# A change to a kernel

A Trainium2 kernel in raw Bass. Each change is traced through the code before it is run; then its result is given, and at the end why.

## The inputs

From the reference program:

~~~python
kernel_name = 'mk_gps_d1_gnn_r32_99d6c5'
~~~

The reference program's inputs, by name, type and shape:

~~~text
x: float32 [3125, 256]
src: int32 [53125]
dst: int32 [53125]
L0_gnn_W: float32 [256, 256]
L0_gnn_a_src: float32 [8, 32]
L0_gnn_a_dst: float32 [8, 32]
L0_mix_Wqkv: float32 [768, 256]
L0_mix_bqkv: float32 [768]
L0_mix_Wproj: float32 [256, 256]
L0_mix_bproj: float32 [256]
L0_mix_temperature: float32 [1, 8, 1, 1]
L0_ffn_W1: float32 [256, 1024]
L0_ffn_b1: float32 [1024]
L0_ffn_Wg: float32 [1024, 8]
L0_ffn_bg: float32 [8]
L0_ffn_Wd: float32 [8, 1024, 256]
L0_ffn_bd: float32 [8, 256]
~~~

## The kernel

This version passes the check below. Parts that the changes do not touch are left out, as marked.

~~~python
import concourse.bass as bass
from concourse import mybir
from contextlib import ExitStack
F32, BF16, I32 = mybir.dt.float32, mybir.dt.bfloat16, mybir.dt.int32
ALU, ACT, AX = mybir.AluOpType, mybir.ActivationFunctionType, mybir.AxisListType
ds = bass.ds
N, C, H, D = 3125, 256, 8, 32
P, T = 125, 25
E = 2 * 25000 + N
EP = 128
ET = -(-E // EP)
SLOTS = 8
# ... lines 13 to 15 left out
XW = C + H
ROW = 3 * XW
NACC = N + EP
HID, NE = 1024, 8
ST = (N + NE * 127) // 128
HROW = HID + C
# ... lines 22 to 26 left out
SCALE = float(D) ** 0.25
PRE = 8
class Stage:
    def __init__(self, sem, pre=PRE):
        self.sem, self.pre = sem, pre
# ... lines 32 to 35 left out
def build(nc, x, src, dst, dst0, W, a_src, WqkvT, bqkv, WprojT, bproj, temp, W1, b1, Wg, bg, Wd, bd, out,
          table, hidden):
    with ExitStack() as ctx:
# ... lines 39 to 56 left out
        def over(a, parts, off, dims):
            return bass.AP(a.tensor, a.offset + off, [[a.ap[0][0], parts], *dims])
        def at(a, t, lo=0, hi=None):
            hi = a.shape[-1] if hi is None else hi
            return a[:, ds(t, 1), lo:hi].rearrange("p o c -> p (o c)")
        ident = sb("ident", [128, 128])
        W_sb, slot_i, slot_hi, slot_lo, order_f, order_i, order_p = region(
            [("W_sb", [128, 2, XW], F32)],
# ... lines 65 to 77 left out
        dloc_set = sb("dloc_set", [128, ET])
        dloc_tile = sb("dloc_tile", [128, ET])
        span = sb("span", [128, 1])
        span_all = sb("span_all", [128, 1])
        span_i = sb("span_i", [128, 1], I32)
# ... lines 83 to 90 left out
        normeps = sb("normeps", [P, 2 * H])
# ... lines 92 to 105 left out
        hmax = sb("hmax", [P, H])
        hmaxall = sb("hmaxall", [P, H])
# ... lines 108 to 111 left out
        raw_all, kkx0, qkv, ss, ss2, nrm, rcp, rn, mixo = region(
            [("raw_all", [P, T, XW], F32)],
# ... lines 114 to 116 left out
        (tb_all, acc, wsum, hp, h0, h1, hT, dxn, dxs, gl,
         lg_all, ex, r_a, r_b, r_c, r_d, r_e, r_f, r_g, r_h, ev32, is_lo, is_hi, spread, hs0, hs1, hs2, hs3) = region(
            [("tb_all", [P, T, ROW], BF16)],
            [("acc", [128, 2, NACC], F32), ("wsum", [128, NACC], F32)],
            [("hp", [P, 2, HID], F32), ("h0", [P, HID], F32), ("h1", [P, HID], F32), ("hT", [128, 8, P], F32),
             ("dxn", [P, 2, C], F32), ("dxs", [128, 2, 2, P], F32), ("gl", [128, P], F32),
             ("lg_all", [P, T, NE], F32), ("ex", [P, T, NE], F32), ("r_a", [P, T, NE], F32), ("r_b", [P, T, NE], F32),
# ... lines 124 to 127 left out
        (xnT_all, W1_sb, b1_bc, bd_bc, TQ, nn, rnn, yT) = region(
            [("xnT_all", [128, 2, N], F32)],
            [("W1_sb", [128, 2, HID], F32), ("b1_bc", [P, HID], F32), ("bd_bc", [128, NE * C], F32),
# ... lines 131 to 156 left out
        hb = [h0, h1]
# ... lines 158 to 160 left out
        B = [bank(f"bank{i}") for i in range(8)]
        psG = [B[0], B[1]]
        psN = [B[5], B[6]]
        psH = [3, 0]
        names = []
        def sem(name):
            names.append(name)
            return ctx.enter_context(nc.semaphore(name))
        stages = []
        def stage(name, pre=PRE):
            s = Stage(sem(name), pre)
            stages.append(s)
# ... lines 173 to 179 stand in the diff
        hs_in = [sem(f"hs_in{b}") for b in range(4)]
        out_done = [sem(f"out_done{b}") for b in range(4)]
        dve_chain, pool_chain, kx_ready, kx_turned, r_shifted, r_chosen, r_counts, r_spread, r_ordered = (sem(s) for s in (
            "dve_chain", "pool_chain", "kx_ready", "kx_turned", "r_shifted", "r_chosen", "r_counts", "r_spread", "r_ordered"))
        consts, routed, acc_clear = sem("consts"), sem("routed"), sem("acc_clear")
        waited = {k: sem(f"waited_{k}") for k in ("act", "dve", "pool", "pe")}
        (a_xn, a_tr, a_xs, a_xnT, a_mm, a_raw, a_y, a_hi, a_r1, a_mid, a_lo) = (stage(s) for s in (
            "a_xn", "a_tr", "a_xs", "a_xnT", "a_mm", "a_raw", "a_y", "a_hi", "a_r1", "a_mid", "a_lo"))
        g_idx, g_oh, g_mm, g_acc = (stage(s) for s in ("g_idx", "g_oh", "g_mm", "g_acc"))
        g_do, g_dist = stage("g_do"), stage("g_dist")
        r_idx, r_oh, r_acc = stage("r_idx"), stage("r_oh"), stage("r_acc")
        r_mm = stage("r_mm", 12)
        (k_xs, k_mm, k_qkv, k_sq, k_ss, k_mx, k_nrm, k_rc, k_rn, k_kn, k_kkv, k_kc, k_acc) = (
            stage(s) for s in ("k_xs", "k_mm", "k_qkv", "k_sq", "k_ss", "k_mx", "k_nrm", "k_rc", "k_rn", "k_kn", "k_kkv",
                               "k_kc", "k_acc"))
        (q_qd, q_t, q_qq, q_s, q_qT, q_f0, q_f, q_p, q_T, q_tq, q_nr, q_nn, q_rn, q_yev, q_pm, q_mo) = (
            stage(s) for s in ("q_qd", "q_t", "q_qq", "q_s", "q_qT", "q_f0", "q_f", "q_p", "q_T", "q_tq", "q_nr", "q_nn",
                               "q_rn", "q_yev", "q_pm", "q_mo"))
# ... lines 198 to 207 stand in the diff
                body(i * 2 + 1, 1, i)
            body(T - 1, 0, T // 2)
        def skewed(e, front, back):
            front(0, 0, 0)
            with e.Fori(0, T // 2) as i:
                front(i * 2 + 1, 1, i)
                back(i * 2, 0, i)
                front(i * 2 + 2, 0, i + 1)
                back(i * 2 + 1, 1, i)
            back(T - 1, 0, T // 2)
        def pipeline(e, count, unroll, *bodies):
            lead = max(l for _, l in bodies)
# ... lines 220 to 239 left out
        def if_spread(e):
            return e.If(e.value_load(span_i[0:1, 0:1], min_val=0, max_val=N) > WIN - 1)
        def row_bc(a, n, parts):
            return bass.AP(a.tensor, a.offset, [[0, parts], [1, n]])
        block = ctx.enter_context(nc.Block())
        @block.sync
        def _(sp):
# ... lines 247 to 252 left out
            for s in stages:
                sp.sem_inc(s.sem, s.pre)
# ... lines 255 to 264 left out
            def table_out(t, b, i):
                sp.wait_ge(a_lo.sem, a_lo.done(t))
                sp.dma_start(table[ds(t * P, P), :], at(tb_all, t)).then_inc(tab_out, 16)
# ... lines 268 to 270 left out
            for c in range(5):
                sp.dma_start(mixo[:, 5 * c:5 * c + 5, :],
                             hidden[5 * c * P:5 * (c + 1) * P, HID:HROW].rearrange("(t p) c -> p t c", p=P)).then_inc(xb_in, 16)
            sp.wait_ge(k_mm.sem, k_mm.done(T - 1))
            sp.wait_ge(consts, 1)
            sp.dma_start(Wg_sb[:, :, 0:NE], Wg.rearrange("(k p) e -> p k e", p=128)).then_inc(late_in, 16)
            sp.dma_start(W1_sb[:, :, :], W1.rearrange("(k p) n -> p k n", p=128)).then_inc(late_in, 16)
            sp.dma_start(b1_bc[:, :], row_bc(b1, HID, P)).then_inc(late_in, 16)
            sp.dma_start(bd_bc[:, :], row_bc(bd, NE * C, 128)).then_inc(late_in, 16)
            sp.wait_ge(g_final, 1)
            sp.wait_ge(q_mo.sem, q_mo.done(T - 1))
            for e in range(NE):
                sp.dma_start(Wd_sb[:, :, e * C:(e + 1) * C], Wd[e].rearrange("(k p) c -> p k c", p=128)).then_inc(wd_in, 16)
            def x1_store(t, b, i):
                sp.wait_ge(c_x1.sem, c_x1.done(t))
                sp.dma_start(hidden[ds(t * P, P), HID:HROW], at(mixo, t)).then_inc(x1_out, 16)
# ... lines 287 to 294 stand in the diff
            sp.wait_ge(tab_out, 16 * T)
            def out_stored(s, b, i):
                sp.wait_ge(out_done[b], i * 16 + 16)
                sp.sem_inc(e_scd.sem, 1)
            pipeline(sp, ST, 4, (out_stored, 0))
        @block.gpsimd
        def _(pool):
            n = [0]
            def link(ins):
                n[0] += 1
                ins.then_inc(pool_chain, 1)
                pool.wait_ge(pool_chain, n[0])
            def gate():
                pool.sem_inc(waited["pool"], 1)
# ... lines 309 to 319 left out
            link(pool.memset(headmask[:, :], 0.0))
            for hq in range(4):
                link(pool.memset(headmask[D * hq:D * hq + D, D * hq:D * hq + D], 1.0))
            link(pool.tensor_copy(blockones[:, :], headmask[:, :]))
            link(pool.memset(rones[:, :], 1.0))
            link(pool.affine_select(out=rtri[:, :], in_=rones[:, :], compare_op=ALU.is_gt, fill=0.0, base=0,
                                    pattern=[[1, P]], channel_multiplier=-1))
            link(pool.memset(Wg_sb[:, :, :], 0.0))
            link(pool.memset(Mdiag[:, :, :], 0.0))
            pool.memset(Mlin[:, :, :], 0.0).then_inc(consts, 1)
            def keep_xnT(t, b, i):
                pool.wait_ge(a_xs.sem, a_xs.done(t))
# ... lines 332 to 339 stand in the diff
                pool.tensor_tensor(x_all[:, 5 * c:5 * c + 5, :], x_all[:, 5 * c:5 * c + 5, :],
                                   over(bproj_bc[:, :], P, 0, [[0, 5], [1, C]]), ALU.add).then_inc(xb_made, 1)
# ... lines 342 to 349 stand in the diff
            def gather(u, b, i):
                pool.wait_ge(g_mm.sem, g_mm.ago(u, 2))
                gate()
                pool.tensor_copy(iidx[:, b, :], src_sb[:, ds(u * SLOTS, SLOTS)]).then_inc(g_idx.sem, 1)
                pool.wait_ge(g_idx.sem, g_idx.done(u))
                gate()
                for j in range(SLOTS):
                    pool.indirect_dma_start(out=rows[:, b, j, :], out_offset=None, in_=table,
                                            in_offset=bass.IndirectOffsetOnAxis(ap=iidx[:, b, j:j + 1], axis=0)
                                            ).then_inc(rows_in[b], 16)
            pipeline(pool, SETS, 2, (gather, 0))
            def regather(u, b, i):
                pool.wait_ge(r_mm.sem, u * SLOTS + (r_mm.pre - SLOTS))
                gate()
                pool.tensor_copy(iidx[:, b, :], src_sb[:, ds(u * SLOTS, SLOTS)]).then_inc(r_idx.sem, 1)
                pool.wait_ge(r_idx.sem, r_idx.done(u))
                gate()
                for j in range(SLOTS):
# ... lines 368 to 374 stand in the diff
            pool.wait_ge(d_hout.sem, d_hout.done(T - 1))
            pool.wait_ge(x1_out, 16 * T)
            pool.wait_ge(routed, 1)
            def fetch(s, b, i):
                pool.wait_ge(e_o.sem, e_o.ago(s, 4))
                pool.wait_ge(e_scd.sem, e_scd.ago(s, 8))
                gate()
                pool.tensor_copy(ix[:, b:b + 1], order_i[:, ds(s, 1)]).then_inc(e_ix.sem, 1)
                pool.wait_ge(e_ix.sem, e_ix.done(s))
                gate()
                pool.indirect_dma_start(out=hsb[b % 4][:, :], out_offset=None, in_=hidden,
                                        in_offset=bass.IndirectOffsetOnAxis(ap=ix[:, b:b + 1], axis=0),
                                        bounds_check=N - 1, oob_is_err=False).then_inc(hs_in[b % 4], 16)
            def put(s, b, i):
                pool.wait_ge(e_o.sem, e_o.done(s))
                gate()
                pool.indirect_dma_start(out=out, out_offset=bass.IndirectOffsetOnAxis(ap=ix[:, b:b + 1], axis=0),
# ... lines 392 to 395 left out
        def _(act):
            def gate():
                act.sem_inc(waited["act"], 1)
            act.wait_ge(stats_v, 1)
            act.activation(rstd[:, :], var[:, :], ACT.Sqrt).then_inc(stats_s, 1)
            def keep(t, b, i):
                act.wait_ge(a_tr.sem, a_tr.done(t))
                act.wait_ge(a_mm.sem, a_mm.ago(t, 2))
                act.wait_ge(a_xnT.sem, a_xnT.ago(t, 2))
                act.activation(xs[:, b, :, :], over(B[2 + b][:, :], 128, 0, [[P, 2], [1, P]]), ACT.Copy).then_inc(a_xs.sem, 1)
            def raw(t, b, i):
                act.wait_ge(a_mm.sem, a_mm.done(t))
# ... lines 408 to 415 stand in the diff
                act.activation(at(tb_all, t, 0, C), yw[:, b, :], ACT.Copy).then_inc(a_hi.sem, 1)
            def part_mid(t, b, i):
                act.wait_ge(a_r1.sem, a_r1.done(t))
                gate()
                act.activation(at(tb_all, t, C, 2 * C), y1[:, b, :], ACT.Copy).then_inc(a_mid.sem, 1)
            pipeline(act, T, 4, (part_hi, 1), (part_mid, 0))
            def k_stage(t, b, i):
                act.wait_ge(k_mm.sem, k_mm.ago(t, 2))
                gate()
                act.activation(kxs[:, b, :, :], xnT_all[:, :, ds(t * P, P)], ACT.Copy).then_inc(k_xs.sem, 1)
            def k_norm(t, b, i):
                act.wait_ge(k_qkv.sem, k_qkv.done(t))
# ... lines 428 to 433 left out
                act.wait_ge(k_kn.sem, k_kn.done(t))
                act.wait_ge(k_acc.sem, k_acc.ago(t, 2))
                act.activation(kkx[b][:, :, KW:KW + D], kd[:, :, 0:D], ACT.Copy)
                act.activation(over(kc[:, b, :], P, 0, [[D, H], [1, D]]), kd[:, :, 0:D], ACT.Copy).then_inc(k_kc.sem, 1)
            def k_onehot(u, b, i):
                act.wait_ge(g_mm.sem, g_mm.ago(u, 2))
                act.wait_ge(g_oh.sem, g_oh.ago(u, 1))
                gate()
                act.activation(doff[:, :], dloc_set[:, ds(u * SLOTS, SLOTS)], ACT.Copy).then_inc(g_do.sem, 1)
                act.wait_ge(g_do.sem, g_do.done(u))
                for j in range(SLOTS):
                    ins = act.activation(onehot[:, b, j, 0:WIN], iota_bf[:, 0:WIN], ACT.Abs, bias=doff[:, j:j + 1], scale=-1.0)
# ... lines 446 to 452 stand in the diff
            act.wait_ge(a_xnT.sem, a_xnT.done(T - 1))
            def clear_sums(t, b, i):
                if isinstance(t, int) and t == 0:
# ... lines 456 to 462 stand in the diff
                gate()
                act.activation(qd[:, :, 0:D], over(at(q_all, t), P, 0, [[D, H], [1, D]]), ACT.Copy)
                act.activation(qd[:, :, D:48], over(at(q_all, t), P, 0, [[D, H], [1, 16]]), ACT.Copy)
                act.activation(qs[:, :], at(q_all, t), ACT.Copy).then_inc(q_qd.sem, 1)
            def q_turned(t, b, i):
                act.wait_ge(q_t.sem, q_t.done(t))
                act.wait_ge(q_p.sem, q_p.ago(t * 2, 3))
                act.wait_ge(q_tq.sem, q_tq.ago(t, 2))
                act.activation(qT[:, b, :, :], over(B[7][:, :], 128, 0, [[P, 2], [1, P]]), ACT.Copy).then_inc(q_qT.sem, 1)
                act.activation(F0[:, b, :, :], over(B[7][:, :], 128, 0, [[P, 2], [1, P]]), ACT.Square).then_inc(q_f0.sem, 1)
            def q_pairs(h):
                def evacuate(t, b, i):
# ... lines 475 to 483 left out
            def c_stage(t, b, i):
                act.wait_ge(c_mm.sem, c_mm.ago(t, 2))
                gate()
                act.activation(c_w[:, b, :], wsum[:, ds(t * P, P)], ACT.Copy)
                act.activation(c_acc[:, b, :, :], acc[:, :, ds(t * P, P)], ACT.Copy).then_inc(c_in1.sem, 1)
            pipeline(act, T, 2, (c_stage, 0))
            act.wait_ge(stats_v, 2)
            act.activation(rstd[:, :], var[:, :], ACT.Sqrt).then_inc(stats_s, 1)
# ... lines 492 to 495 left out
            def d_gelu(t, b, i):
                act.wait_ge(d_hout.sem, d_hout.ago(t, 2))
                act.wait_ge(d_ht.sem, d_ht.ago(t * 2, 3))
                for hf in range(2):
                    act.wait_ge(d_hb.sem, d_hb.done(t * 2 + hf))
                    act.activation(hb[b][:, 512 * hf:512 * hf + 512], hp[:, b, 512 * hf:512 * hf + 512],
                                   ACT.Gelu).then_inc(d_ge.sem, 1)
            def d_evac(t, b, i):
                act.wait_ge(d_ht.sem, d_ht.done(t * 2 + 1))
                act.wait_ge(d_lm.sem, d_lm.ago(t, 1))
                act.activation(hT[:, 4:8, :], over(B[6][:, :], 128, 0, [[P, 4], [1, P]]), ACT.Copy).then_inc(d_e1.sem, 1)
            def d_partial(t, b, i):
                act.wait_ge(d_lm.sem, d_lm.done(t))
                act.wait_ge(d_ls.sem, d_ls.ago(t, 1))
# ... lines 510 to 516 stand in the diff
                act.activation(hsT[:, b, 1, :], B[5 + 2 * b][:, :], ACT.Copy).then_inc(e_e1.sem, 1)
            pipeline(act, ST, 2, (e_evac, 0))
        @block.vector
        def _(dve):
            n = [0]
            def link(ins):
                n[0] += 1
                ins.then_inc(dve_chain, 1)
                dve.wait_ge(dve_chain, n[0])
            def gate():
                dve.sem_inc(waited["dve"], 1)
            def layer_norm_stats(k):
                def col(c):
# ... lines 530 to 532 left out
                link(dve.tensor_tensor(delta[:, :], col(1), col(4), ALU.subtract))
# ... lines 534 to 536 left out
                dve.tensor_scalar(var[:, :], var[:, :], LN_EPS, None, ALU.add).then_inc(stats_v, 1)
                dve.wait_ge(stats_s, k)
                link(dve.reciprocal(delta[:, :], rstd[:, :]))
                link(dve.tensor_copy(rstd[:, :], delta[:, :]))
                link(dve.scalar_tensor_tensor(nmr[:, :], mean[:, :], -0.5, rstd[:, :], ALU.mult, ALU.mult))
            def row_stats(c):
                dve.wait_ge(x_in[c], 16)
                for t in range(5 * c, 5 * c + 5):
                    dve.bn_stats(st_all[:, t, :], x_all[:, t, :])
            for c in range(3):
                row_stats(c)
            dve.wait_ge(w_in, 32)
            link(dve.tensor_tensor(wa_prod[:, :, :], W_sb[:, :, 0:C], over(asrc_bc[:, :], 128, 0, [[0, 2], [1, C]]), ALU.mult))
            for k in range(2):
                link(dve.tensor_reduce(W_sb[:, k, C:XW], over(wa_prod[:, :, :], 128, k * C, [[D, H], [1, D]]), AX.X, ALU.add))
            for c in range(3, 5):
# ... lines 553 to 559 stand in the diff
                                  ALU.mult, ALU.add).then_inc(a_xn.sem, 1)
            pairs(dve, normalise)
            dve.wait_ge(e_in, 64)
# ... lines 563 to 575 stand in the diff
            link(dve.tensor_copy(wp[1], w1[:, :, :]))
            link(dve.tensor_tensor(wp[2], w1[:, :, :], wp[1], ALU.subtract))
            def weigh(t, b, i):
                dve.wait_ge(a_hi.sem, a_hi.ago(t, 4))
                dve.wait_ge(a_r1.sem, a_r1.ago(t, 4))
                dve.tensor_tensor(over(yw[:, b, :], P, 0, [[D, H], [1, D]]),
                                  over(at(raw_all, t), P, 0, [[D, H], [1, D]]),
                                  over(at(raw_all, t), P, C, [[1, H], [0, D]]), ALU.mult).then_inc(a_y.sem, 1)
            def rest(t, b, i):
                dve.wait_ge(a_hi.sem, a_hi.done(t))
                dve.wait_ge(a_lo.sem, a_lo.ago(t, 4))
                dve.tensor_tensor(y1[:, b, :], yw[:, b, :], at(tb_all, t, 0, C), ALU.subtract).then_inc(a_r1.sem, 1)
            def low(t, b, i):
                dve.wait_ge(a_mid.sem, a_mid.done(t))
                dve.tensor_tensor(at(tb_all, t, 2 * C, 3 * C), y1[:, b, :], at(tb_all, t, C, 2 * C),
                                  ALU.subtract).then_inc(a_lo.sem, 1)
            pipeline(dve, T, 4, (weigh, 3), (rest, 2), (low, 0))
            dve.wait_ge(consts, 1)
            dve.tensor_reduce(partsum[:, :], over(ident[:, :], 128, 8, [[1, NE], [32, 4], [8, 3]]), AX.XY, ALU.add)
            dve.tensor_reduce(gatesum[:, :], over(ident[:, :], 128, 0, [[1, NE], [32, 4]]), AX.X, ALU.add)
            def g_onehot(u, b, i):
                dve.wait_ge(g_mm.sem, g_mm.ago(u, 2))
                dve.tensor_tensor(onehot[:, b, :, 0:WIN], over(iota_bf[:, :], 128, 0, [[0, SLOTS], [1, WIN]]),
                                  over(dloc_set[:, ds(u * SLOTS, SLOTS)], 128, 0, [[1, SLOTS], [0, WIN]]),
                                  ALU.is_equal).then_inc(g_oh.sem, 1)
            def g_add(u, b, i):
                first = dve.value_load(base_row[0:1, ds(u * SLOTS, 1)], min_val=0, max_val=N - 1)
                dve.wait_ge(g_mm.sem, g_mm.done(u))
                dve.wait_ge(g_acc.sem, g_acc.ago(u, 1))
                dve.tensor_tensor(acc[:, :, ds(first, WIN)], acc[:, :, ds(first, WIN)],
# ... lines 606 to 613 stand in the diff
            link(dve.memset(normfac[:, H:], SCALE))
# ... lines 615 to 621 stand in the diff
                    dve.memset(acc[:, :, :], 0.0).then_inc(acc_clear, 1)
                    dve.wait_ge(acc_clear, 2)
            def k_bias(t, b, i):
                dve.wait_ge(k_mm.sem, k_mm.done(t))
                dve.wait_ge(k_acc.sem, k_acc.ago(t, 2))
                dve.tensor_tensor(qkv[:, b, 0:512], B[2][0:P, :], bqkv_bc[:, 0:512], ALU.add)
                dve.tensor_tensor(qkv[:, b, 512:768], B[3][0:P, 0:C], bqkv_bc[:, 512:768], ALU.add).then_inc(k_qkv.sem, 1)
            def k_sums(t, b, i):
                dve.wait_ge(k_sq.sem, k_sq.done(t))
                dve.wait_ge(k_mx.sem, k_mx.ago(t, 1))
                dve.tensor_reduce(ss[:, :], sq[:, :].rearrange("p (a d) -> p a d", d=D), AX.X, ALU.add).then_inc(k_ss.sem, 1)
                dve.wait_ge(k_ss.sem, k_ss.done(t))
                dve.wait_ge(k_nrm.sem, k_nrm.ago(t, 1))
                dve.tensor_tensor(ss2[:, :], ss[:, :], normeps[:, :], ALU.max).then_inc(k_mx.sem, 1)
# ... lines 636 to 659 left out
            for g in range(2):
# ... lines 661 to 663 left out
                    srcA = over(accA[:, :], 128, dd * D, [[D, nd], [1, D]]) if dd < 16 else over(accC[:, :], 128, 66 * g, [[D, 1], [1, D]])
                    ins = dve.tensor_scalar(KV[:, g, dd:dd + nd, :], srcA, f, None, ALU.mult)
                ins.then_inc(kx_ready, 1)
                dve.tensor_scalar(KL[:, g, 0, :], accC[:, 66 * g + D:66 * g + 2 * D], SCALE ** 2 / N, None, ALU.mult)
                dve.tensor_scalar(vsum[:, g:g + 1], accC[:, 66 * g + 2 * D:66 * g + 2 * D + 1], SCALE ** 4 / N, None, ALU.mult)
                dve.tensor_scalar(ksum[:, g:g + 1], accC[:, 132 + 129 * g + 128:132 + 129 * g + 129], SCALE ** 2 / N, None, ALU.mult)
                link(dve.scalar_tensor_tensor(Mgram[:, g, :], accC[:, 132 + 129 * g:132 + 129 * g + 128], 0.5 / N,
                                              headmask[:, :], ALU.mult, ALU.mult))
                dve.transpose(KL[:, g, 2, :], KV[:, g, 0, :])
                link(dve.transpose(KL[:, g, 1, :], KL[:, g, 0, :]))
                for M, k in ((Mdiag, 2), (Mlin, 1)):
                    dve.tensor_tensor(over(M[:, g, :], 128, 0, [[D, 4], [1, D]]), over(KL[:, g, k, :], 128, 0, [[0, 4], [1, D]]),
                                      over(headmask[:, :], 128, 0, [[D, 4], [1, D]]), ALU.mult)
# ... lines 677 to 683 stand in the diff
                for g in range(2):
                    ins = dve.scalar_tensor_tensor(TQ[:, g, :], B[4][:, g * P:(g + 1) * P], ksum[:, g:g + 1],
                                                   qT[:, b, g, :], ALU.add, ALU.mult)
                ins.then_inc(q_tq.sem, 1)
            def q_features(hf):
                def multiply(t, b, i):
                    dve.wait_ge(q_qd.sem, q_qd.done(t))
                    dve.wait_ge(q_s.sem, q_s.ago(t * 8 + 4 * hf, 5))
                    dve.tensor_tensor(over(qq[:, :, :], P, 4 * hf * 16 * D, [[16 * D, 4], [D, 16], [1, D]]),
                                      over(qd[:, :, :], P, 4 * hf * 48, [[48, 4], [0, 16], [1, D]]),
                                      over(qd[:, :, :], P, 4 * hf * 48 + 1, [[48, 4], [1, 16], [1, D]]), ALU.mult).then_inc(q_qq.sem, 1)
                return multiply
            def q_divide(t, b, i):
                dve.wait_ge(q_nr.sem, q_nr.done(t))
                dve.wait_ge(q_rn.sem, q_rn.ago(t, 1))
                dve.tensor_scalar(nn[:, :, :], over(B[4][:, :], 128, 2 * P, [[P, 2], [1, P]]), SCALE ** 4, None,
# ... lines 700 to 718 left out
                     (beside_q(g_onehot), 2), (q_numerators, 1), (q_features(1), 2))
            def redo_onehot(m, j, i):
                dve.wait_ge(r_mm.sem, r_mm.ago(m, 4))
                dve.tensor_scalar(onehot[:, 0, j, :], iota_bf[:, :], dloc_tile[:, ds(m, 1)], None, ALU.is_equal).then_inc(r_oh.sem, 1)
            def redo_add(m, j, i):
                first = dve.value_load(base_row[0:1, ds(m, 1)], min_val=0, max_val=N - 1)
                dve.wait_ge(r_mm.sem, r_mm.done(m))
                dve.wait_ge(r_acc.sem, r_acc.ago(m, 1))
                dve.tensor_tensor(acc[:, :, ds(first, EP)], acc[:, :, ds(first, EP)],
                                  over(psG[j % 2][:, :], 128, 0, [[EP, 2], [1, EP]]), ALU.add)
                dve.tensor_tensor(wsum[0:32, ds(first, EP)], wsum[0:32, ds(first, EP)], psG[j % 2][0:32, 2 * EP:3 * EP],
                                  ALU.add).then_inc(r_acc.sem, 1)
# ... lines 731 to 738 stand in the diff
            def c_guard(t, b, i):
                dve.wait_ge(c_mm.sem, c_mm.done(t))
                dve.tensor_scalar(c_den[:, b, :], B[2 + b][0:P, C:C + H], 1e-16, None, ALU.add).then_inc(c_dn.sem, 1)
            def c_invert(t, b, i):
                dve.wait_ge(c_dn.sem, c_dn.done(t))
                dve.reciprocal(c_rcp[:, b, :], c_den[:, b, :]).then_inc(c_rc.sem, 1)
            def c_quotient(t, b, i):
                dve.wait_ge(c_rc.sem, c_rc.done(t))
                dve.tensor_tensor(over(c_out[:, b % 2, :], P, 0, [[D, H], [1, D]]), over(B[2 + b][:, :], P, 0, [[D, H], [1, D]]),
                                  over(c_rcp[:, b, :], P, 0, [[1, H], [0, D]]), ALU.mult).then_inc(c_q.sem, 1)
            def c_residual(t, b, i):
                dve.wait_ge(c_q.sem, c_q.done(t))
# ... lines 751 to 760 left out
            def d_norm(t, b, i):
                dve.wait_ge(d_tr.sem, d_tr.ago(t, 2))
                dve.tensor_scalar(dxn[:, b, :], at(mixo, t), rstd[:, ds(t, 1)], nmr[:, ds(t, 1)],
# ... lines 764 to 768 left out
                    dve.tensor_tensor(hp[:, b, 512 * hf:512 * hf + 512], B[psH[b] + hf][0:P, :],
                                      b1_bc[:, 512 * hf:512 * hf + 512], ALU.add).then_inc(d_hb.sem, 1)
                return add
            def d_evac(t, b, i):
                dve.wait_ge(d_ht.sem, d_ht.done(t * 2))
                dve.wait_ge(d_lm.sem, d_lm.ago(t, 1))
                dve.tensor_copy(hT[:, 0:4, :], over(B[5][:, :], 128, 0, [[P, 4], [1, P]])).then_inc(d_e0.sem, 1)
            def d_logits(t, b, i):
                dve.wait_ge(d_ls.sem, d_ls.done(t))
                dve.tensor_tensor(at(lg_all, t), B[7][0:P, P:P + NE], bg_bc[:, :], ALU.add).then_inc(d_lg.sem, 1)
            pipeline(dve, T, 2, (d_norm, 5), (d_bias(0), 3), (d_logits, 0), (d_bias(1), 3), (d_evac, 2))
            dve.wait_ge(d_lg.sem, d_lg.done(T - 1))
# ... lines 781 to 787 stand in the diff
            link(dve.tensor_tensor(r_b[:, :, :], r_a[:, :, :], over(iota8[:, :], P, 0, [[0, T], [1, NE]]), ALU.add))
            link(dve.tensor_reduce(r_e[:, :], r_b[:, :, :], AX.X, ALU.min))
            link(dve.tensor_tensor(r_a[:, :, :], r_b[:, :, :], over(r_e[:, :], P, 0, [[1, T], [0, NE]]), ALU.is_equal))
            dve.sem_inc(r_chosen, 1)
            dve.wait_ge(r_counts, 1)
            link(dve.tensor_copy(r_c[:, :, :], over(B[3][:, :], P, 0, [[1, NE], [NE, T]])))
            for e in range(NE):
                link(dve.tensor_tensor_scan(r_d[:, e, :], rones[:, 0:T], r_c[:, e, :], 0.0, ALU.mult, ALU.add))
            link(dve.tensor_scalar(r_g[:, :], over(r_d[:, :, :], P, T - 1, [[T, NE]]), 127.0, None, ALU.add))
            link(dve.tensor_scalar(r_g[:, :], r_g[:, :], 7, 7, ALU.arith_shift_right, ALU.arith_shift_left))
            link(dve.tensor_copy(r_f[:, :], r_g[:, :]))
            link(dve.tensor_tensor_scan(r_h[:, :], rones[:, 0:NE], r_f[:, :], 0.0, ALU.mult, ALU.add))
            link(dve.tensor_tensor(r_f[:, :], r_h[:, :], r_f[:, :], ALU.subtract))
            link(dve.tensor_tensor(r_c[:, :, :], r_d[:, :, :], r_c[:, :, :], ALU.subtract))
# ... lines 802 to 804 left out
            link(dve.tensor_tensor(r_b[:, :, :], r_b[:, :, :], r_a[:, :, :], ALU.mult))
            link(dve.tensor_reduce(r_e[:, :], r_b[:, :, :], AX.X, ALU.add))
# ... lines 807 to 820 left out
            link(dve.tensor_reduce(rexp[:, :], ev32[:, :, :], AX.X, ALU.add))
# ... lines 822 to 827 left out
            dve.sem_inc(routed, 1)
            def e_evac(s, b, i):
                dve.wait_ge(e_tr.sem, e_tr.done(s * 2))
                dve.wait_ge(e_mm.sem, e_mm.ago(s, 2))
                dve.tensor_copy(hsT[:, b % 2, 0, :], B[4 + 2 * (b % 2)][:, :]).then_inc(e_e0.sem, 1)
            def e_out(s, b, i):
                col = dve.value_load(experts_i[0:1, ds(s, 1)], min_val=0, max_val=(NE - 1) * C)
                dve.wait_ge(e_mm.sem, e_mm.done(s))
                dve.wait_ge(e_o.sem, e_o.ago(s, 1))
                dve.tensor_tensor(t1[:, :], B[2 + b % 2][:, 0:C], bd_bc[:, ds(col, C)], ALU.add).then_inc(e_t1.sem, 1)
                dve.wait_ge(e_scd.sem, e_scd.ago(s, 2))
                dve.wait_ge(e_t1.sem, e_t1.done(s))
                dve.scalar_tensor_tensor(so[:, b % 2, :], t1[:, :], order_p[:, ds(s, 1)], hsb[b][:, HID:HROW],
                                         ALU.mult, ALU.add).then_inc(e_o.sem, 1)
            pipeline(dve, ST, 4, (e_evac, 1), (e_out, 0))
# ... lines 843 to 849 stand in the diff
                for k in range(2):
                    ins = pe.transpose(B[2 + b][:, k * P:(k + 1) * P], xn[:, b, 128 * k:128 * k + 128], ident[0:P, 0:P])
                ins.then_inc(a_tr.sem, 1)
            def a_back(t, b, i):
                pe.wait_ge(a_xs.sem, a_xs.done(t))
                pe.wait_ge(a_raw.sem, a_raw.ago(t, 2))
                for k in range(2):
                    ins = pe.matmul(B[4 + b][0:P, 0:XW], xs[:, b, k, :], W_sb[:, k, :], start=(k == 0), stop=(k == 1))
                ins.then_inc(a_mm.sem, 1)
            skewed(pe, a_front, a_back)
            def g_part(u, b, i, part):
                if part == 0:
# ... lines 862 to 869 left out
                                      stop=(j == SLOTS - 1 and low == 2), skip_group_check=True)
                for j in range(2 * part, 2 * part + 2):
                    q = j % 4
                    ins = pe.matmul(psG[b][32 * q:32 * q + 32, 2 * EP:2 * EP + WIN], rows[:, b, j, 3 * C - 8:ROW],
                                    onehot[:, b, j, 0:WIN], start=False, stop=(j >= 4), skip_group_check=True)
                if part == 3:
                    ins.then_inc(g_mm.sem, 1)
            def g_set(u, b, i):
                for part in range(4):
                    g_part(u, b, i, part)
            pe.wait_ge(consts, 1)
            pe.wait_ge(a_raw.sem, a_raw.done(T - 1))
# ... lines 882 to 888 stand in the diff
                for k in range(2):
                    pe.matmul(B[2][0:P, :], kxs[:, b, k, :], WqkvT_sb[:, k, 0:512], start=(k == 0), stop=(k == 1))
                for k in range(2):
                    ins = pe.matmul(B[3][0:P, 0:C], kxs[:, b, k, :], WqkvT_sb[:, k, 512:768], start=(k == 0), stop=(k == 1))
                ins.then_inc(k_mm.sem, 1)
            def k_back(t, b, i):
                v = qkv[:, b, 2 * C:3 * C]
                pe.wait_ge(k_kkv.sem, k_kkv.done(t))
                pe.wait_ge(k_kc.sem, k_kc.done(t))
                for g in range(2):
                    for hq in range(4):
                        h = 4 * g + hq
# ... lines 901 to 907 left out
                for g in range(2):
                    kn = kc[:, b, 128 * g:128 * g + 128]
                    pe.matmul(B[6][:, 132 + 129 * g:132 + 129 * g + 128], kn, kn, start=False, stop=False, skip_group_check=True)
                    ins = pe.matmul(B[6][:, 132 + 129 * g + 128:132 + 129 * g + 129], kn, kkx[b][:, 0, 576:577],
                                    start=False, stop=False, skip_group_check=True)
                ins.then_inc(k_acc.sem, 1)
            pipeline(pe, T, 2, (k_back, 0), (k_front, 2), (g_set, 1))
            for g in range(2):
                pe.wait_ge(kx_ready, 1 + g)
                for G in range(4):
                    ins = pe.transpose(B[2 + g][:, 128 * G:128 * G + 128], over(KV[:, g, :, :], 128, (4 * G + 1) * D, [[1, 128]]),
                                       ident[:, :])
# ... lines 920 to 926 stand in the diff
                pe.wait_ge(q_f0.sem, q_f0.ago(t, 1))
                for g in range(2):
                    ins = pe.transpose(B[7][:, g * P:(g + 1) * P], qs[:, 128 * g:128 * g + 128], ident[0:P, 0:P])
                ins.then_inc(q_t.sem, 1)
            def q_products(t, b, g):
                pe.wait_ge(q_f.sem, q_f.done(t * 8 + 4 * g + 3))
                for G in range(4):
                    for hq in range(4):
                        ins = pe.matmul(psN[b][D * hq:D * hq + D, g * P:(g + 1) * P], Mpair[:, g, G, D * hq:D * hq + D],
                                        F[g][:, hq, G, :], start=False, stop=(G == 3), skip_group_check=True)
                ins.then_inc(q_p.sem, 1)
            BESIDE = (1, 3, 4, 6)
# ... lines 939 to 1016 left out
            def d_turn_hidden(t, b, i):
                for hf in range(2):
                    pe.wait_ge(d_ge.sem, d_ge.done(t * 2 + hf))
                    pe.wait_ge((d_e0, d_e1)[hf].sem, d_e0.ago(t, 1))
                    for k in range(4):
                        ins = pe.transpose(B[5 + hf][:, k * P:(k + 1) * P], hb[b][:, 512 * hf + 128 * k:512 * hf + 128 * k + 128], ident[0:P, 0:P])
# ... lines 1023 to 1037 left out
            pe.matmul(B[2][0:P, 0:T * NE], rtri[:, :], r_a[:, :, :].rearrange("p t e -> p (t e)"), start=True, stop=True)
            pe.matmul(B[3][0:P, 0:T * NE], rones[:, :], r_a[:, :, :].rearrange("p t e -> p (t e)"), start=True, stop=True).then_inc(r_counts, 1)
# ... lines 1040 to 1053 left out
            def e_product(s, b, i):
                col = pe.value_load(experts_i[0:1, ds(s, 1)], min_val=0, max_val=(NE - 1) * C)
# ... lines 1056 to 1058 left out
                for k in range(8):
                    ins = pe.matmul(B[2 + b % 2][:, 0:C], hsT[:, b % 2, k // 4, 128 * (k % 4):128 * (k % 4) + 128], Wd_sb[:, k, ds(col, C)],
# ... lines 1061 to 1063 left out
def kernel(**inputs):
# ... lines 1065 to 1087 left out
    args.append(nc.dram_tensor("hidden", (N, HROW), _mybir.dt.float32, kind="Internal").ap())
# ... lines 1089 to 1091 left out
~~~

## The check

Each version is built for the chip and then run in the instruction-level simulator with its race detector on. The run must end, and the outputs must be finite and agree with the reference within bounds. A version can fail by a data race, a semaphore race, a deadlock, NaN or inf, wrong values, a read of memory that it has not written, or a refusal by the build. The simulator fills memory that was never written with NaN and refuses most reads of bytes that still belong to an earlier tile.

## Change 1, to the kernel above

~~~diff
--- before.py
+++ after.py
@@ -173,7 +173,7 @@
             return s
         w_in, e_in, c_in, late_in, wd_in = (sem(s) for s in ("w_in", "e_in", "c_in", "late_in", "wd_in"))
         x_in = [sem(f"x_in{c}") for c in range(5)]
-        tab_out, x1_out, h_dma = (sem(s) for s in ("tab_out", "x1_out", "h_dma"))
+        tab_out, x1_out, hidden_out = (sem(s) for s in ("tab_out", "x1_out", "hidden_out"))
         rows_in = [sem("rows_in0"), sem("rows_in1")]
         redo_in = [sem("redo_in0"), sem("redo_in1")]
         xb_out, xb_in, xb_made, g_final = sem("xb_out"), sem("xb_in"), sem("xb_made"), sem("g_final")
@@ -198,10 +198,13 @@
         (c_in1, c_mm, c_dn, c_rc, c_q, c_x1) = (stage(s) for s in ("c_in1", "c_mm", "c_dn", "c_rc", "c_q", "c_x1"))
         (d_xn, d_tr, d_xs, d_mm, d_hb, d_ge, d_hout, d_ht, d_e0, d_e1, d_lm, d_gl, d_ls, d_lg) = (stage(s) for s in (
             "d_xn", "d_tr", "d_xs", "d_mm", "d_hb", "d_ge", "d_hout", "d_ht", "d_e0", "d_e1", "d_lm", "d_gl", "d_ls", "d_lg"))
-        p_idx = stage("p_idx")
         (e_ix, e_tr, e_e0, e_e1, e_mm, e_t1, e_o, e_scd) = (stage(s) for s in (
             "e_ix", "e_tr", "e_e0", "e_e1", "e_mm", "e_t1", "e_o", "e_scd"))
-        stats_v, stats_s, big_v, big_s, big_p = (sem(s) for s in ("stats_v", "stats_s", "big_v", "big_s", "big_p"))
+        stats_v, stats_s = sem("stats_v"), sem("stats_s")
+        weights_exp, logits_exp = sem("weights_exp"), sem("logits_exp")
+        (head_cols, spans, span_max, span_int, hmax_tile, hmax_all, a_shifted, kkx_ones, matrices, sums_cleared) = (
+            sem(s) for s in ("head_cols", "spans", "span_max", "span_int", "hmax_tile", "hmax_all", "a_shifted",
+                             "kkx_ones", "matrices", "sums_cleared"))
         def pairs(e, body):
             with e.Fori(0, T // 2) as i:
                 body(i * 2, 0, i)
@@ -287,8 +290,8 @@
             pairs(sp, x1_store)
             def h_store(t, b, i):
                 sp.wait_ge(d_ge.sem, d_ge.done(t * 2 + 1))
-                sp.dma_start(hidden[ds(t * P, P), 0:HID], hb[b][:, :]).then_inc(h_dma, 16)
-                sp.wait_ge(h_dma, t * 16 + 16)
+                sp.dma_start(hidden[ds(t * P, P), 0:HID], hb[b][:, :]).then_inc(hidden_out, 16)
+                sp.wait_ge(hidden_out, t * 16 + 16)
                 sp.sem_inc(d_hout.sem, 1)
             pairs(sp, h_store)
             sp.wait_ge(x1_out, 16 * T)
@@ -332,8 +335,8 @@
                 gate()
                 pool.tensor_copy(xnT_all[:, :, ds(t * P, P)], xs[:, b, :, :]).then_inc(a_xnT.sem, 1)
             pairs(pool, keep_xnT)
-            pool.wait_ge(big_v, 3)
-            pool.partition_all_reduce(hmaxall[:, :], hmax[:, :], P, bass.bass_isa.ReduceOp.max).then_inc(big_p, 1)
+            pool.wait_ge(hmax_tile, 1)
+            pool.partition_all_reduce(hmaxall[:, :], hmax[:, :], P, bass.bass_isa.ReduceOp.max).then_inc(hmax_all, 1)
             pool.wait_ge(c_in, 96)
             pool.wait_ge(a_xn.sem, a_xn.done(T - 1))
             for c in range(5):
@@ -342,8 +345,8 @@
                 pool.wait_ge(xb_made, c + 1)
                 pool.dma_start(hidden[5 * c * P:5 * (c + 1) * P, HID:HROW].rearrange("(t p) c -> p t c", p=P),
                                x_all[:, 5 * c:5 * c + 5, :]).then_inc(xb_out, 16)
-            pool.wait_ge(big_v, 2)
-            pool.partition_all_reduce(span_all[:, :], span[:, :], 128, bass.bass_isa.ReduceOp.max).then_inc(big_p, 1)
+            pool.wait_ge(spans, 1)
+            pool.partition_all_reduce(span_all[:, :], span[:, :], 128, bass.bass_isa.ReduceOp.max).then_inc(span_max, 1)
             pool.wait_ge(tab_out, 16 * T)
             pool.wait_ge(e_in, 64)
             pool.wait_ge(xb_out, 80)
@@ -368,7 +371,7 @@
                     pool.indirect_dma_start(out=rows[:, b, j, :], out_offset=None, in_=table,
                                             in_offset=bass.IndirectOffsetOnAxis(ap=iidx[:, b, j:j + 1], axis=0)
                                             ).then_inc(redo_in[b], 16)
-            pool.wait_ge(big_v, 5)
+            pool.wait_ge(span_int, 1)
             with if_spread(pool):
                 pool.wait_ge(g_mm.sem, g_mm.done(SETS - 1))
                 pipeline(pool, SETS, 2, (regather, 0))
@@ -408,8 +411,8 @@
                 gate()
                 act.activation(at(raw_all, t), B[4 + b][0:P, 0:XW], ACT.Copy).then_inc(a_raw.sem, 1)
             skewed(act, keep, raw)
-            act.wait_ge(big_v, 4)
-            act.activation(raw_all[:, :, C:XW], raw_all[:, :, C:XW], ACT.Exp).then_inc(big_s, 1)
+            act.wait_ge(a_shifted, 1)
+            act.activation(raw_all[:, :, C:XW], raw_all[:, :, C:XW], ACT.Exp).then_inc(weights_exp, 1)
             def part_hi(t, b, i):
                 act.wait_ge(a_y.sem, a_y.done(t))
                 gate()
@@ -446,7 +449,7 @@
                 ins.then_inc(g_dist.sem, 1)
                 act.wait_ge(g_dist.sem, g_dist.done(u))
                 act.activation(onehot[:, b, :, 0:WIN], onehot[:, b, :, 0:WIN], ACT.Relu, bias=1.0, scale=-1.0).then_inc(g_oh.sem, 1)
-            act.wait_ge(big_v, 2)
+            act.wait_ge(spans, 1)
             act.wait_ge(consts, 1)
             act.wait_ge(a_lo.sem, a_lo.done(T - 1))
             act.wait_ge(xb_out, 80)
@@ -456,7 +459,7 @@
                     act.wait_ge(tab_out, 16 * T)
                     act.activation(wsum[:, :], over(iota_bf[:, :], 128, 0, [[0, NACC]]), ACT.Copy, scale=0.0).then_inc(acc_clear, 1)
             pipeline(act, T, 2, (k_stage, 3), (k_norm, 1), (clear_sums, 1), (k_keep, 1), (k_onehot, 2))
-            act.wait_ge(big_v, 7)
+            act.wait_ge(matrices, 1)
             def q_copy(t, b, i):
                 act.wait_ge(q_t.sem, q_t.ago(t, 1))
                 act.wait_ge(q_qq.sem, q_qq.ago(t * 2, 1))
@@ -510,7 +513,7 @@
                 act.activation(gl[:, :], B[7][:, 0:P], ACT.Copy).then_inc(d_gl.sem, 1)
             pipeline(act, T, 2, (d_partial, 0), (d_keep, 4), (d_gelu, 3), (d_evac, 2))
             act.wait_ge(r_shifted, 1)
-            act.activation(ex[:, :, :], r_a[:, :, :], ACT.Exp).then_inc(big_s, 1)
+            act.activation(ex[:, :, :], r_a[:, :, :], ACT.Exp).then_inc(logits_exp, 1)
             def e_evac(s, b, i):
                 act.wait_ge(e_tr.sem, e_tr.done(s * 2 + 1))
                 act.wait_ge(e_mm.sem, e_mm.ago(s, 2))
@@ -553,7 +556,7 @@
                 row_stats(c)
             link(dve.memset(normeps[:, H:], 1e-24))
             layer_norm_stats(1)
-            dve.memset(normeps[:, 0:H], (1e-12 / SCALE) ** 2).then_inc(big_v, 1)
+            dve.memset(normeps[:, 0:H], (1e-12 / SCALE) ** 2).then_inc(head_cols, 1)
             def normalise(t, b, i):
                 dve.wait_ge(a_tr.sem, a_tr.ago(t, 2))
                 dve.tensor_scalar(xn[:, b, :], at(x_all, t), rstd[:, ds(t, 1)], nmr[:, ds(t, 1)],
@@ -563,13 +566,13 @@
             link(dve.tensor_tensor(dloc_tile[:, :], waste[:, :], baseb[:, :], ALU.subtract))
             link(dve.tensor_tensor(dloc_set[:, :], waste[:, :], over(baseb[:, :], 128, 0, [[SLOTS, SETS], [0, SLOTS]]),
                                    ALU.subtract))
-            dve.tensor_reduce(span[:, :], dloc_set[:, :], AX.X, ALU.max).then_inc(big_v, 1)
+            dve.tensor_reduce(span[:, :], dloc_set[:, :], AX.X, ALU.max).then_inc(spans, 1)
             dve.wait_ge(a_raw.sem, a_raw.done(T - 1))
-            dve.tensor_reduce(hmax[:, :], raw_all[:, :, C:XW].rearrange("p t h -> p h t"), AX.X, ALU.max).then_inc(big_v, 1)
-            dve.wait_ge(big_p, 1)
+            dve.tensor_reduce(hmax[:, :], raw_all[:, :, C:XW].rearrange("p t h -> p h t"), AX.X, ALU.max).then_inc(hmax_tile, 1)
+            dve.wait_ge(hmax_all, 1)
             dve.tensor_tensor(raw_all[:, :, C:XW], raw_all[:, :, C:XW], over(hmaxall[:, :], P, 0, [[0, T], [1, H]]),
-                              ALU.subtract).then_inc(big_v, 1)
-            dve.wait_ge(big_s, 1)
+                              ALU.subtract).then_inc(a_shifted, 1)
+            dve.wait_ge(weights_exp, 1)
             w0, wp = raw_all[:, :, C:XW], [tb_all[:, :, 3 * C + H * k:3 * C + H * k + H] for k in range(3)]
             link(dve.tensor_copy(wp[0], w0))
             link(dve.tensor_tensor(w1[:, :, :], w0, wp[0], ALU.subtract))
@@ -606,8 +609,8 @@
                                   over(psG[b][:, :], 128, 0, [[EP, 2], [1, WIN]]), ALU.add)
                 dve.tensor_tensor(wsum[:, ds(first, WIN)], wsum[:, ds(first, WIN)], psG[b][:, 2 * EP:2 * EP + WIN],
                                   ALU.add).then_inc(g_acc.sem, 1)
-            dve.wait_ge(big_p, 2)
-            dve.tensor_copy(span_i[:, :], span_all[:, :]).then_inc(big_v, 1)
+            dve.wait_ge(span_max, 1)
+            dve.tensor_copy(span_i[:, :], span_all[:, :]).then_inc(span_int, 1)
             dve.wait_ge(c_in, 96)
             dve.wait_ge(xb_out, 80)
             link(dve.tensor_scalar(normfac[:, 0:H], temp_bc[:, :], SCALE, None, ALU.mult))
@@ -615,7 +618,7 @@
             dve.wait_ge(a_lo.sem, a_lo.done(T - 1))
             for b in range(2):
                 link(dve.memset(kkx[b][:, :, KW + D:KROW], 1.0))
-            dve.sem_inc(big_v, 1)
+            dve.sem_inc(kkx_ones, 1)
             def clear_sums(t, b, i):
                 if isinstance(t, int) and t == 0:
                     dve.wait_ge(tab_out, 16 * T)
@@ -677,7 +680,7 @@
             for g in range(2):
                 dve.wait_ge(kx_turned, g + 1)
                 link(dve.tensor_copy(Mpair[:, g, :, :], over(B[2 + g][:, :], 128, 0, [[128, 4], [1, 128]])))
-            dve.sem_inc(big_v, 1)
+            dve.sem_inc(matrices, 1)
             def q_weigh(t, b, i):
                 dve.wait_ge(q_T.sem, q_T.done(t))
                 dve.wait_ge(q_nr.sem, q_nr.ago(t, 1))
@@ -731,8 +734,8 @@
             dve.wait_ge(g_acc.sem, g_acc.done(SETS - 1))
             with if_spread(dve):
                 dve.memset(acc[:, :, :], 0.0)
-                dve.memset(wsum[:, :], 0.0).then_inc(big_v, 1)
-                dve.wait_ge(big_v, 8)
+                dve.memset(wsum[:, :], 0.0).then_inc(sums_cleared, 1)
+                dve.wait_ge(sums_cleared, 1)
                 pipeline(dve, ET, 4, (redo_onehot, 2), (redo_add, 0))
                 dve.wait_ge(r_acc.sem, r_acc.done(ET - 1))
             dve.sem_inc(g_final, 1)
@@ -781,7 +784,7 @@
             link(dve.tensor_reduce(r_e[:, :], lg_all[:, :, :], AX.X, ALU.max))
             link(dve.tensor_tensor(r_a[:, :, :], lg_all[:, :, :], over(r_e[:, :], P, 0, [[1, T], [0, NE]]), ALU.subtract))
             dve.sem_inc(r_shifted, 1)
-            dve.wait_ge(big_s, 2)
+            dve.wait_ge(weights_exp, 1)
             link(dve.tensor_reduce(r_e[:, :], ex[:, :, :], AX.X, ALU.add))
             link(dve.reciprocal(prob[:, :], r_e[:, :]))
             link(dve.tensor_scalar(r_a[:, :, :], ex[:, :, :], 1.0, -8.0, ALU.is_ge, ALU.mult))
@@ -843,7 +846,7 @@
         @block.tensor
         def _(pe):
             pe.wait_ge(pool_chain, 2)
-            pe.wait_ge(big_v, 1)
+            pe.wait_ge(head_cols, 1)
             def a_front(t, b, i):
                 pe.wait_ge(a_xn.sem, a_xn.done(t))
                 pe.wait_ge(a_xs.sem, a_xs.ago(t, 2))
@@ -882,7 +885,7 @@
             for bnk in (4, 5, 6):
                 pe.matmul(B[bnk][:, :], Mdiag[:, 0, :], over(Mdiag[:, :, :], 128, 0, [[0, 4], [1, 128]]), start=True, stop=True)
             pe.wait_ge(c_in, 96)
-            pe.wait_ge(big_v, 6)
+            pe.wait_ge(kkx_ones, 1)
             def k_front(t, b, i):
                 pe.wait_ge(k_xs.sem, k_xs.done(t))
                 pe.wait_ge(k_qkv.sem, k_qkv.ago(t, 1))
@@ -920,7 +923,7 @@
                 ins.then_inc(kx_turned, 1)
                 u = BETWEEN[g]
                 g_set(u, u % 2, u // 2)
-            pe.wait_ge(big_v, 7)
+            pe.wait_ge(matrices, 1)
             def q_turn(t, b, i):
                 pe.wait_ge(q_qd.sem, q_qd.done(t))
                 pe.wait_ge(q_mo.sem, q_mo.ago(t, 2))
~~~

### Trace

1. The hunks, in order.
- Names: `h_dma` becomes `hidden_out`.
- Semaphores: stage `p_idx` goes; `big_v`, `big_s`, `big_p` split into `weights_exp`, `logits_exp` and ten single-purpose names.
- sync `h_store`: increments and waits on `hidden_out`.
- pool: `big_v` 3 becomes `hmax_tile` 1, `big_p` becomes `hmax_all`; `big_v` 2 becomes `spans` 1, with `span_max`; `big_v` 5 becomes `span_int` 1.
- act: `big_v` 4 becomes `a_shifted` 1, `big_s` becomes `weights_exp`; `big_v` 2 becomes `spans`; `big_v` 7 becomes `matrices`; the second Exp increments `logits_exp`.
- dve: increments `head_cols`, `spans`, `hmax_tile`, `a_shifted`, `span_int`, `kkx_ones`, `matrices`, `sums_cleared`; waits `hmax_all`, `weights_exp` 1, `span_max` 1, `sums_cleared` 1; the wait before the reduce of `ex` becomes `weights_exp` 1.
- pe: `head_cols` 1, `kkx_ones` 1, `matrices` 1.

2. `h_store`: `.then_inc(hidden_out, 16)`, then `sp.wait_ge(hidden_out, t * 16 + 16)`. t=0 waits 16, t=12 waits 208, t=24 waits 400, with one DMA outstanding each time. Same count under a new name. Does another printed line use `h_dma`? None does; the count stays private to sync.

3. `p_idx` removed. Sync loops `for s in stages: sp.sem_inc(s.sem, s.pre)`, so one fewer preset is issued. Printed code holds no `p_idx` use. Total semaphores: minus `h_dma`, `p_idx`, `big_v`, `big_s`, `big_p` (5), plus `hidden_out`, 2, and 10 (13), so net +8. The visible names: w_in etc. 5, x_in 5, three, four, four, hs 4 and out 4, nine chain names, three, four waited: 45. Stages: a 11, g 6, r 4, k 13, q 16, c 6, d 14, e 8 = 78. Add stats 2, exp 2 and ten = 14. That is 137; left-out parts may hold a few more. The Trainium skill gives 256 on the core, of which some are reserved, so the count likely fits.

4. The old `big_v` order on vector: 1 `normeps`, 2 `span`, 3 `hmax`, 4 shifted weights, 5 `span_i`, 6 kkx ones, 7 matrices, 8 the clear under the spread branch. Each old threshold maps: pe 1 to `head_cols`, pool 3 to `hmax_tile`, pool 2 to `spans`, pool 5 to `span_int`, act 4 to `a_shifted`, act 2 to `spans`, act 7 and pe 7 to `matrices`, pe 6 to `kkx_ones`, dve 8 to `sums_cleared`. Each new name has exactly one increment of 1.

5. Does a cumulative wait lose coverage? Old `big_v` >= 3 needed three increments, any of which an earlier instruction could give; in a single engine those come in order. Pool's new wait `hmax_tile` 1 comes from the reduce that writes `hmax`, the very operand of `partition_all_reduce`. Pool's wait for `spans` comes from the reduce that writes `span`. Act's wait `a_shifted` comes from the subtraction on `raw_all[:, :, C:XW]`, which the Exp reads. Each is direct.

6. Act at the k stage: `spans` 1 guards `dloc_set`, read by `k_onehot`. `dloc_set` is written by a linked op ahead of the `span` reduce, so the link's wait finished it. Covered.

7. pe `head_cols`: increments on the memset of `normeps`, placed after the W_sb reduces, which are linked: `link(dve.tensor_reduce(W_sb[:, k, C:XW], ...))`. So the pe read of `W_sb[:, k, :]` follows. Is `normeps[:, 0:H]` itself read later without a wait? `k_sums` reads it on vector, after many linked operations and waits that depend on later vector work. Previously `big_v` 2 or more on another engine gave that too: pe's `big_v` 6 implied the memset. Now pe waits `head_cols` at its start, before `k_mm`, which `k_bias` waits for. Order kept.

8. `sem_inc(kkx_ones, 1)` follows two linked memsets of `kkx`, so completion is waited for before the sequencer increment. pe `kkx_ones` 1 then reads. Does pe lose the knowledge that `span_i` is written (old 5)? pe uses `if_spread` in left-out lines, if at all; pe waits `matrices` or `kkx_ones` after. `span_i` is written by `tensor_copy(...).then_inc(span_int, 1)`, then linked operations follow on vector. Vector issues in FIFO order, and the linked `normfac` operation waits on its own completion behind it; then the chain runs to `kkx_ones`. The Trainium skill's VectorE queue being strict FIFO supports that ordering. Act's use, if any, lies far later as well. It closes on the printed lines.

9. `sums_cleared`: inside `if_spread(dve)`, the wsum memset increments, then vector waits 1. The acc memset precedes it on the same in-order queue. Inside the branch only; no outside wait on the name. Same reach as old 8.

10. pool sequence: `hmax_all` 1 from the first reduce, `span_max` 1 from the second. Vector waits `hmax_all` 1 before subtracting with `hmaxall`, and `span_max` 1 before copying `span_all`. Matches old `big_p` 1 and 2.

11. The exps. Act's first Exp gives `weights_exp` 1; vector waits it before `wp[0]`. Act's second, `act.activation(ex[:, :, :], r_a[:, :, :], ACT.Exp).then_inc(logits_exp, 1)`, raises `logits_exp`. The vector line is now `dve.wait_ge(weights_exp, 1)` before `dve.tensor_reduce(r_e[:, :], ex[:, :, :], AX.X, ALU.add)`. Is there anything else that waits on `logits_exp`? No printed line does. `weights_exp` became 1 at the weight step early in the kernel, so this wait passes at once.

12. So what orders the `ex` read after the write? Vector does `dve.sem_inc(r_shifted, 1)`, passes the stale wait, and issues the reduce of `ex`. Act must first see `r_shifted`, then run 25*8 = 200 elements per partition, about 186 + 0.833*200 = 350 ns by the Trainium skill's formula. The read and the Exp write of `ex` have no semaphore between them. Vector then also writes `r_a` in `tensor_scalar(r_a[:, :, :], ex..., ALU.is_ge, ALU.mult)` while act may still read `r_a`. Two unordered pairs on SBUF: RAW on `ex`, WAR on `r_a`.

13. What would show first? `ex` lies in a region shared with other tensors (`tb_all`, `acc`), so its bytes may be old. With a race detector on, the unordered pair is reported at the access itself, since no semaphore path exists. Later edges, such as pe's counts, do not run from the Exp to this reduce.

14. Weighing: all renamed waits but one keep their producer. The wait in front of the `ex` reduce names the earlier Exp's semaphore and is already met, leaving act's write of `ex` and vector's read unordered. A data race is forecast; wrong probabilities or NaN would be only its consequence, and no hang arises as every wait has its increment.

Verdict before the run: it fails with a data race (chance of passing: 2 in 100).

### Result

The version failed with a data race.

~~~text
RaceCondition: Single-core race (core 0)
READ(ex) without proper synchronization with prior op WRITE(ex) which is Activation instruction #980, but this READ is only synchronized with Activation instructions through #979.
Prior Instruction I-1770 : ACT Activation wait:S[r_shifted]>=1 out=[dt.float32@ex_set:[[200, 125], [1, 200]]] in=[dt.float32@r_a_set:[[200, 125], [1, 200]], 0, 1, 0] func=ActivationFunctionType.Exp  update:S[logits_exp]++1
Current Instruction I-3388 : DVE TensorReduce wait:S[weights_exp]>=1 out=[dt.float32@r_e_set:[[25, 125], [1, 25]]] in=[dt.float32@ex_set:[[200, 125], [8, 25], [1, 8]]] op=AluOpType.add axis=AxisListType.X  update:S[dve_chain]++1
~~~

## Trying a fix

Steps 11 and 12 found it: I-3388, the vector reduce of `ex`, waits for `weights_exp` >= 1, already met, while I-1770, the second Exp (Activation #980), raises `logits_exp`. The repair must make that vector wait name `logits_exp`; no other printed wait shows this slip.

~~~diff
--- before.py
+++ after.py
@@ -785,5 +785,5 @@
             link(dve.tensor_tensor(r_a[:, :, :], lg_all[:, :, :], over(r_e[:, :], P, 0, [[1, T], [0, NE]]), ALU.subtract))
             dve.sem_inc(r_shifted, 1)
-            dve.wait_ge(weights_exp, 1)
+            dve.wait_ge(logits_exp, 1)
             link(dve.tensor_reduce(r_e[:, :], ex[:, :, :], AX.X, ALU.add))
             link(dve.reciprocal(prob[:, :], r_e[:, :]))
~~~

The reduce now waits for the increment that the second Exp makes on completion, which orders both its write of `ex` and its read of `r_a` before vector's later instructions. `logits_exp` has one increment of 1, so the count is reachable, and Act needs only `r_shifted`, raised just before. No semaphore is added. The remaining risk is a left-out use of a removed name, unlikely since the build got as far as the race, or a later race hidden by this one. Chance of passing: 95 in 100.

The patched version passed the check.

The pass confirms that the build and the values hold with the vector wait on `logits_exp`, and that no second fault shows in the check. The patch cures the fault: the single hunk was tested alone and adds only the order that the reduce needs. It gives up no part of the split, and the printed lines show no other place to mend.

## Why change 1 failed

The deciding rule is that engines are ordered only through semaphores. Before the change both Exps raised `big_s`, and the wait in front of the `ex` reduce asked for 2, a count that took the second Exp to reach. A chip could be harmed too: no semaphore there holds vector back, so it could sum old or partial `ex`, though no chip run is shown.

The trace in hindsight. The forecast was right. Steps 11 and 12 decided it, and both hold.

The result settles the `ex` pair. Step 12 also named a write of `r_a` by `tensor_scalar` while act may still read it; the message does not report that pair. The patched version does not have it, because its wait on `logits_exp` comes before both the reduce and that write.

Step 8 rested on left-out lines for pe and act (`if_spread` "in left-out lines, if at all"), and step 3 allowed for unseen names. The patched version keeps all the other renames, so the check accepts them.

To carry over. When a shared counting semaphore is split into one name per event, pair each wait with the increment of the instruction whose data it guards, or with one ordered after that instruction has completed. A new name that is raised but never awaited, beside a wait on another name that was already met earlier, is a sign of a lost order; it is lost if no other chain of waits gives it.
